# A change to a kernel

A Trainium2 kernel in raw Bass. Each change is traced through the code before it is run; then its result is given, and at the end why.

## The inputs

From the reference program:

~~~python
kernel_name = 'mk_vit_tower_cls_d2_tok_img1024_r4_02f7ba'
~~~

The reference program's inputs, by name, type and shape:

~~~text
x: float32 [64, 64, 64, 3]
cls_tok: float32 [1, 1, 256]
L0_tok_W: float32 [768, 256]
L0_attn_W_qkv: float32 [768, 256]
L0_attn_b_qkv: float32 [768]
L0_attn_W_out: float32 [256, 256]
L0_attn_b_out: float32 [256]
L0_ffn_in_proj_w: float32 [768, 256]
L0_ffn_in_proj_b: float32 [768]
L0_ffn_out_proj_w: float32 [256, 256]
L0_ffn_out_proj_b: float32 [256]
L0_ffn_gate_w: float32 [8, 256]
L0_ffn_gate_b: float32 [8]
L0_ffn_expert_w: float32 [8, 256, 256]
L0_ffn_expert_b: float32 [8, 256]
L0_ffn_ln1_w: float32 [256]
L0_ffn_ln1_b: float32 [256]
L0_ffn_ln2_w: float32 [256]
L0_ffn_ln2_b: float32 [256]
L1_attn_w_gate: float32 [256, 4]
L1_attn_w_q: float32 [256, 128]
L1_attn_w_k: float32 [4, 256, 128]
L1_attn_w_v: float32 [4, 256, 256]
L1_attn_w_gk1: float32 [4, 256, 16]
L1_attn_w_gk2: float32 [4, 16, 128]
L1_attn_b_gk: float32 [4, 128]
L1_attn_w_ks: float32 [256, 128]
L1_attn_w_vs: float32 [256, 256]
L1_attn_w_gk1s: float32 [256, 16]
L1_attn_w_gk2s: float32 [16, 128]
L1_attn_b_gks: float32 [128]
L1_attn_w_g: float32 [256, 256]
L1_attn_w_o: float32 [256, 256]
L1_attn_norm_w: float32 [64]
L1_ffn_Wr: float32 [256, 8]
L1_ffn_Wg: float32 [8, 256, 512]
L1_ffn_Wu: float32 [8, 256, 512]
L1_ffn_Wd: float32 [8, 512, 256]
L1_ffn_Sg: float32 [256, 512]
L1_ffn_Su: float32 [256, 512]
L1_ffn_Sd: float32 [512, 256]
~~~

## The kernel

This version passes the check below. Parts that the changes do not touch are left out, as marked.

~~~python
from contextlib import ExitStack
import concourse.bass as bass
from concourse import mybir
F32 = mybir.dt.float32
BF16 = mybir.dt.bfloat16
U32 = mybir.dt.uint32
ALU = mybir.AluOpType
ACT = mybir.ActivationFunctionType
AX = mybir.AxisListType
B, PATCHES, S = 64, 16, 17
E = 256
KC = E // 128
FEAT = 768
FC = FEAT // 128
SEQS = 7
TOK = SEQS * S
GROUPS = -(-B // SEQS)
PAIRS = GROUPS // 2
LAST_TOK = (B - (GROUPS - 1) * SEQS) * S
# ... lines 20 to 25 left out
NE1, FF = 8, 512
EPS = 1e-5
FAR = -1e30
GATE_NORM = 16.0
QSCALE1 = float(DK) ** -0.5
SLOTS_USED = CAP * SEQS
# ... lines 32 to 37 stand in the diff
def pair_blocks(parts, at):
    out = []
    for steps in parts:
        wide = SEQS * (steps[-1] + 1)
        out.append((at, wide))
# ... lines 43 to 51 left out
EG_AT = QS_AT + S * QH
# ... lines 53 to 55 left out
TILES = (2 * B * S + NE1 * 127) // 128
FULL = -(-B * S // 128)
REGION = FULL * 128
EW = 2 * KC * FF + (FF // 128) * E
PACKS = {
# ... lines 61 to 65 left out
    "l0f": [("w_gate0", KC * NE0), ("b_gate0", NE0), ("w_exp0", KC * NE0 * E), ("b_exp0", E),
            ("ln1_w", E), ("ln1_b", E), ("ln2_w", E), ("ln2_b", E)],
    "l1": [("w_gate1", KC * MEM), ("w_g", KC * E), ("wq", KC * 128), ("wks", KC * 128), ("wvs", KC * E),
           ("wk", KC * MEM * 128), ("wv", KC * MEM * E), ("bgk", DECAYS), ("upto", TOK), ("same", TOK), ("seq9", 1),
# ... lines 70 to 80 stand in the diff
FREED = 2
TAIL_TILES = 4
LEAD_TILES = 2
AHEAD = 4
WIDE = FF // 128 * TOK
def view(ap, off, *dims):
    return bass.AP(ap.tensor, ap.offset + off, [list(ap.ap[0])] + [list(d) for d in dims])
PLACES = {
    "pe": {
# ... lines 90 to 97 left out
        "route": (262.1, 299.8, 333.8),
# ... lines 99 to 162 left out
class Steps:
    def __init__(self, eng, sem):
        self.eng, self.sem, self.n = eng, sem, 0
    def mark(self, ins):
        ins.then_inc(self.sem, 1)
        self.n += 1
    def wait(self):
        self.eng.wait_ge(self.sem, self.n)
    def end(self):
        self.wait()
        self.eng.sem_clear(self.sem)
# ... lines 174 to 178 left out
        at = next(due[0][2], None)
# ... lines 180 to 189 left out
def all_groups(eng, name, begin, front, back, route, shared, once=lambda: None):
    at = PLACES[name]
# ... lines 192 to 194 left out
    r = lambda u, i, key="route": placed(at[key], route(u, i))
# ... lines 196 to 203 left out
def tower_kernel(nc, xp_d, packs_d, masks_d, experts_d, xs_d, y_d, out_d):
    with ExitStack() as ctx, ExitStack() as phase1:
        def keep(name, shape, dt=F32):
            return ctx.enter_context(nc.sbuf_tensor(name, shape, dt))
        def sb(name, shape, dt=F32):
            return phase1.enter_context(nc.sbuf_tensor(name, shape, dt))
        def sem(name):
            return ctx.enter_context(nc.semaphore(name))
# ... lines 212 to 218 stand in the diff
        used = 0
        for k, w in ARENA.items():
            pack[k] = arena[:, used:used + w]
            used += w
        area = sb("area", [128, AREA])
        pack["gk"] = area[:, 0:WIDTH["gk"]]
        xp = [pack["patches"][:, u * FC * TOK:(u + 1) * FC * TOK] for u in (0, 1)]
        C = {}
        for k, parts in PACKS.items():
            at = 0
            for name, w in parts:
                C[name] = pack[k][:, at:at + w]
# ... lines 231 to 243 stand in the diff
        xTs = two("xT_by_step", [128, KC * 128])
        vS = two("v_padded", [128, H0 * 32])
        rdT = two("rdenT", [128, 2 * TOK])
        cT = two("cT", [128, TOK])
        qS, kS = two("q_shared", [128, TOK]), two("k_shared", [128, TOK])
        vsh = two("v_shared", [128, E])
        gs = two("silu_g", [128, E])
        ohT = two("combineT", [128, PAIRM * TOK])
        qM = two("q_mem", [128, MEM * SLOT])
        kM = two("k_mem", [128, MEM * SLOT])
        vM = two("v_mem", [128, PAIRM * E])
        lgz = two("log_decay", [128, DECAYS])
        AbM = two("a_mem", [128, PAIRM * H1 * 128])
        AbS = two("a_shared", [128, H1 * TOK])
        st, mv, ve, rstd = two("st", [128, 6]), two("mv", [128, 2]), two("ve", [128, 1]), two("rstd", [128, 1])
        lg, d8, pr, pr4, mx8 = (two(n, [128, 8]) for n in ("lg", "d8", "pr", "pr4", "mx8"))
        ix = two("ix", [128, 8], U32)
        ixf = two("ixf", [128, 2])
        mxs, ssum, rsum = two("mxs", [128, 1]), two("ssum", [128, 1]), two("rsum", [128, 1])
        mxh = two("mxh", [128, H0])
        nbq = [sb(f"minus_bq{k}", [128, KC]) for k in (0, 1)]
        c0, c1, cw = two("c0", [128, 8]), two("c1", [128, 8]), two("cw", [128, 8])
        p12, rp = two("p12", [128, 1]), two("rp", [128, 1])
# ... lines 267 to 272 stand in the diff
        dA = [U[u][:, 0:SC] for u in (0, 1)]
        kPT = [U[u][:, SC:2 * SC] for u in (0, 1)]
        qT = [U[u][:, 2 * SC:2 * SC + 2 * TOK] for u in (0, 1)]
        pT = [U[u][:, SC:2 * SC] for u in (0, 1)]
# ... lines 277 to 289 left out
        x_landed = [sem(f"x_landed{u}") for u in (0, 1)]
        tok_used = [sem(f"tok_used{u}") for u in (0, 1)]
        landed = {k: sem(f"landed_{k}") for k in ("start", "small", "l0", "late")}
        out_stored = sem("out_stored")
        scattered = [sem(f"scattered{u}") for u in (0, 1)]
        xn_free = [sem(f"xn_free{u}") for u in (0, 1)]
        placed_rows = [sem(f"placed_rows{u}") for u in (0, 1)]
        chosen, counted_rows = sem("chosen"), sem("counted_rows")
        x_kept = [sem(f"x_kept{u}") for u in (0, 1)]
        own_r = sem("dve_route_step")
        cleared = sem("rows_cleared")
        (sh_gated, sh_upped, sh_logged, sh_low, sh_sig, sh_inner, sh_downed, sh_added, sh_act, sh_dve) = (sem(n) for n in (
            "sh_gated", "sh_upped", "sh_logged", "sh_low", "sh_sig", "sh_inner", "sh_downed", "sh_added", "sh_act", "sh_dve"))
        w_landed = sem("expert_weights_landed")
        pool_ready = sem("pool_ready")
        own_f = {e: sem(f"{e}_front_step") for e in ("dve", "act")}
        own_b = {e: sem(f"{e}_back_step") for e in ("dve", "act")}
        stats, rstd_ready, norm = (
            {"a": sem(f"{n}_begin"), "f": sem(f"{n}_front"), "b": sem(f"{n}_back")} for n in (
                "stats", "rstd_ready", "norm"))
        turned, turn_copied = ({"a": sem(f"{n}_begin"), "f": sem(f"{n}_front"), "b": sem(f"{n}_back")} for n in (
            "turned", "turn_copied"))
        projected, gate, logits, softmaxed = ({"f": sem(f"{n}_front"), "b": sem(f"{n}_back")} for n in (
            "projected", "gate", "logits", "softmaxed"))
        qkv, q_copied, k_split, v_copied = ([sem(f"{n}_{k}") for k in (0, 1)] for n in (
            "qkv", "q_copied", "k_split", "v_copied"))
        (scores, maxed, exped, p_turned, pt_act, pt_dve, rden, rden_copied, av, attended,
         res_ready, roped, experts, exp_read, c_ready, c_turned, c_copied, bias_ready) = (sem(n) for n in (
            "scores", "maxed", "exped", "p_turned", "pt_act", "pt_dve", "rden", "rden_copied", "av", "attended", "res_ready", "roped", "experts", "exp_read", "c_ready", "c_turned",
            "c_copied", "bias_ready"))
        bias_scaled = sem("bias_scaled")
        by_step, q_spread, fused, fuse_copied = (sem(n) for n in ("by_step", "q_spread", "fused", "fuse_copied"))
        (g_prod, sh_prod, vs_prod, sh_copied, routed, counted, onehot, weighted, gathered, xg_copied, oh_turned,
         oh_copied, qm_prod, qm_copied, vm_prod, z_prod, z_ready, lned, sig_in, sig_out,
         decays, exponents, sh_exponents, dexped_m, dexped, mem_prod, sh_pairs, a_prod, a_spread, om_prod, om_copied, o_prod, gated,
         rms_ms, rms_ready, gs_ready, gs_scaled, g_copied) = (sem(n) for n in (
# ... lines 326 to 337 left out
        UU = (0, 1)
# ... lines 339 to 341 left out
        def _(sp):
            sp.dma_start(pack["route"][:], packs_d["route"]).then_inc(landed["start"], 16)
            sp.dma_start(pack["tok"], packs_d["tok"]).then_inc(landed["start"], 16)
            for u in UU:
                sp.dma_start(xp[u], xp_d[u]).then_inc(x_landed[u], 16)
            sp.dma_start(pack["gk"][:LOW, :], packs_d["gk"][:LOW, :]).then_inc(landed["small"], 16)
            sp.dma_start(masks[:], masks_d).then_inc(landed["small"], 16)
# ... lines 349 to 359 stand in the diff
                    sp.dma_start(xp[u], xp_d[bass.ds(2 * i + 2 + u, 1)].rearrange("o p f -> (o p) f")).then_inc(x_landed[u], 16)
                for u in UU:
                    sp.wait_ge(scattered[u], i * 32 + 32)
                    sp.sem_inc(xn_free[u], 1)
            for u in UU:
                sp.wait_ge(tok_used[u], PAIRS)
            load_expert = lambda e: sp.dma_start(arena[:, e * EW:(e + 1) * EW], experts_d[:, e * EW:(e + 1) * EW])
            load_expert(0).then_inc(w_landed, 16)
            sp.wait_ge(w_landed, 16)
            sp.wait_ge(norm["b"], nth(PAIRS - 1, 0, LNB, 1))
            for e in range(1, EARLY):
                load_expert(e).then_inc(w_landed, 16)
            sp.wait_ge(dexped_m, nth(PAIRS - 1, 1, PAIRM, 1))
            sp.wait_ge(dexped, nth(PAIRS - 1, 2, SB, 1))
            for e in range(EARLY, EARLY + FREED):
                load_expert(e).then_inc(w_landed, 16)
            for u in UU:
                sp.wait_ge(scattered[u], PAIRS * 32)
        @block.tensor
        def _(pe):
            mm, tp = nc.tensor.matmul, nc.tensor.transpose
            pe.wait_ge(landed["start"], 32)
# ... lines 382 to 407 left out
            def begin(u, i):
# ... lines 409 to 423 left out
                pe.wait_ge(landed["l0"], 16)
# ... lines 425 to 428 left out
            def front(u, i):
                tk = tokens(u, i)
                for k in (0, 1):
# ... lines 432 to 445 left out
                    pe.wait_ge(landed["small"], 32)
# ... lines 447 to 493 left out
                pe.wait_ge(landed["late"], 32)
                pe.wait_ge(turn_copied["f"], nth(i, 2, TC, u))
                gate_product(u, tk, "w_gate0", NE0).then_inc(gate["f"], 1)
                for j in range(4):
# ... lines 498 to 505 left out
                    if j == 2:
                        yield
                        pe.wait_ge(c_ready, nth(i, 0, 1, u))
                        tp(PS[u][:NE0, 0, 128:128 + tk], cw[u][:tk, :], C["turner"][:tk, :tk]).then_inc(c_turned, 1)
                        yield
                        pe.wait_ge(c_copied, nth(i, 0, 1, u))
                        mm(PS[u][:tk, 0, 256:512], cT[u][:NE0, :tk], C["b_exp0"][:NE0, :], start=True, stop=True).then_inc(bias_ready, 1)
            def back(u, i):
# ... lines 514 to 518 left out
                pe.wait_ge(landed["late"], 32)
# ... lines 520 to 536 left out
                mm(PS[u][:tk, 0, 12:12 + MEM], C["same"][:tk, :tk], rt[u][:tk, :], start=True, stop=True).then_inc(counted, 1)
# ... lines 538 to 649 left out
                for hd in range(H1):
                    last = mm(PS[u][:tk, 2, hd * DV:(hd + 1) * DV], AbS[u][:TOK, hd * TOK:hd * TOK + tk],
# ... lines 652 to 659 left out
            def route(u, i):
# ... lines 661 to 663 left out
                turn(u, tk, "b", chunks(xn[u], tk), bank=1)
                yield
                pe.wait_ge(turn_copied["b"], nth(i, 2, TB, u))
                gate_product(u, tk, "w_r", NE1, at=2).then_inc(gate["b"], 1)
# ... lines 668 to 674 stand in the diff
                    if n == 0:
                        pe.wait_ge(w_landed, 16)
                        pe.wait_ge(placed_rows[0], PAIRS + 1)
                    pe.wait_ge(x_kept[n % 2], n // 2 + 2)
                    if n >= 2:
                        pe.wait_ge(sh_inner, n - 1)
                    for f in range(FF // 128):
                        for c in range(KC):
                            last = mm(PS[0][:, 3 * (n % 2), f * TOK:(f + 1) * TOK], w_up(0, c, f),
                                      xT_all[:, (c * GROUPS + n) * TOK:(c * GROUPS + n + 1) * TOK], start=(c == 0), stop=(c == KC - 1))
                    last.then_inc(sh_gated, 1)
                def upped(n):
                    if n >= 1:
                        pe.wait_ge(sh_inner, n)
                    for f in range(FF // 128):
                        for c in range(KC):
                            last = mm(PS[0][:, 1, f * TOK:(f + 1) * TOK], w_up(1, c, f),
                                      xT_all[:, (c * GROUPS + n) * TOK:(c * GROUPS + n + 1) * TOK], start=(c == 0), stop=(c == KC - 1))
                    last.then_inc(sh_upped, 1)
                def downed(n):
                    pe.wait_ge(sh_inner, n + 1)
                    if n >= 1:
                        pe.wait_ge(sh_added, n)
# ... lines 698 to 714 left out
            def once():
                pe.wait_ge(landed["small"], 32)
# ... lines 717 to 723 left out
        def _(act):
            A = nc.scalar.activation
            nc.scalar.preload_act_table_set("natural_log_exp_and_others")
            act.wait_ge(landed["l0"], 16)
            for k in (0, 1):
                A(nbq[k][:], C[f"bqk{k}"][:, 0:KC], ACT.Copy, scale=-float(D0) ** -0.5).then_inc(bias_scaled, 1)
# ... lines 730 to 747 left out
            def front(u, i):
                tk = tokens(u, i)
                own = Steps(act, own_f["act"])
                for k in (0, 1):
# ... lines 752 to 768 left out
                    A(view(pT[u][:tk], 0, [4 * TOK, 2], [TOK, 4], [1, tk]), view(PS[u][:tk, 0, :], 0, *turned_heads), ACT.Copy).then_inc(pt_act, 1)
# ... lines 770 to 774 left out
                    A(rd, rd, ACT.Exp, scale=-1.0).then_inc(rden_copied, 1)
# ... lines 776 to 781 left out
                A(cT[u][:NE0, :], PS[u][:NE0, 0, 128:128 + TOK], ACT.Copy).then_inc(c_copied, 1)
                own.end()
            def back(u, i):
# ... lines 785 to 798 left out
                A(view(xTs[u][:], 0, [128, KC], [SEQS, S], [1, seqs]), view(PS[u][:, 3, :], 0, [TOK, KC], [1, S], [S, seqs]),
                  ACT.Copy).then_inc(by_step, 1)
# ... lines 801 to 804 left out
                A(gs[u][:tk, :], PS[u][:tk, 1, 0:E], ACT.Copy).then_inc(g_copied, 1)
# ... lines 806 to 808 left out
                A(kS[u][:], PS[u][:, 2, TOK:2 * TOK], ACT.Copy).then_inc(sh_copied, 1)
                yield
                act.wait_ge(vs_prod, nth(i, 0, 1, u))
                A(vsh[u][:TOK, :], PS[u][:TOK, 3, 0:E], ACT.Copy).then_inc(sh_copied, 1)
# ... lines 813 to 817 left out
                A(xg[u][:], PS[u][:, 1, :], ACT.Copy).then_inc(xg_copied, 1)
                yield
                act.wait_ge(oh_turned, nth(i, 0, 1, u))
                A(ohT[u][:], PS[u][:, 3, 0:PAIRM * TOK], ACT.Copy).then_inc(oh_copied, 1)
# ... lines 822 to 824 left out
                A(kM[u][:], PS[u][:, 1, 256:512], ACT.Copy).then_inc(qm_copied, 1)
# ... lines 826 to 834 left out
                A(vM[u][:], PS[u][:, 2, :], ACT.Copy).then_inc(qm_copied, 1)
# ... lines 836 to 841 left out
                def sh_exp(b, bank):
                    lo, hi = S_BANKS[b]
                    act.wait_ge(sh_exponents, nth(i, b, SB, u))
                    A(U[u][:, lo:hi], PS[u][:, bank, 0:hi - lo], ACT.Exp, scale=1.0 / GATE_NORM).then_inc(dexped, 1)
# ... lines 846 to 857 left out
                A(oM[u][:], PS[u][:, 1, :], ACT.Copy).then_inc(om_copied, 1)
# ... lines 859 to 861 left out
            def route(u, i):
# ... lines 863 to 867 left out
            def shared():
                for n in range(TAIL_TILES):
# ... lines 870 to 874 left out
                    A(e, e, ACT.Exp, scale=-1.0).then_inc(sh_act, 1)
# ... lines 876 to 880 left out
            def once():
                act.wait_ge(fused, 1)
                for b in range(2):
                    A(wgk[:, b * 512:(b + 1) * 512], PS[1][:, b, :], ACT.Copy)
                A(wgk[:, 1024:GATES * KC * 128], PS[1][:, 2, 0:GATES * KC * 128 - 1024], ACT.Copy).then_inc(fuse_copied, 1)
            all_groups(act, "act", begin, front, back, route, shared, once)
        @block.gpsimd
        def _(pool):
            G = nc.gpsimd
            for u in UU:
                G.memset(vS[u][:], 0.0)
                G.memset(pr4[u][:], -1.0)
# ... lines 893 to 908 stand in the diff
            def begin(u, i):
                yield
                inverse_root(u, TOK, "a", nth(i, 0, 1, u))
            def front(u, i):
                tk = tokens(u, i)
                for k in (0, 1):
                    yield
                    pool.wait_ge(landed["l0"], 16)
# ... lines 917 to 920 left out
                    G.tensor_tensor(hb[u][:tk, :], (h, xa)[k][u][:tk, :], C[f"bo{k}"][:tk, :], ALU.add).then_inc(res_ready, 1)
# ... lines 922 to 927 left out
            def back(u, i):
# ... lines 929 to 934 left out
                pool.wait_ge(landed["late"], 32)
# ... lines 936 to 942 left out
                for p, steps in enumerate(S_PARTS):
# ... lines 944 to 947 left out
                    G.tensor_tensor(e, e, view(kS[u][:], 0, [0, len(steps)], [1, wide]), ALU.mult).then_inc(sh_pairs, 1)
                yield
                pool.wait_ge(landed["late"], 32)
                pool.wait_ge(gs_ready, nth(i, 0, 1, u))
                G.tensor_tensor(gs[u][:tk, :], gs[u][:tk, :], C["norm_w"][:tk, :], ALU.mult).then_inc(gs_scaled, 1)
                yield
                pool.wait_ge(rms_ms, nth(i, 0, 1, u))
                G.tensor_tensor(rs4[u][:tk, :], mse[u][:tk, :], roots[:tk, 0:4], ALU.pow).then_inc(rms_ready, 1)
                yield
                inverse_root(u, tk, "b", nth(i, 0, 1, u))
            def route(u, i):
                tk = tokens(u, i)
                yield
                pool.wait_ge(cleared, NE1 * 16)
                pool.wait_ge(placed_rows[u], i + 2)
                G.tensor_copy(view(xT_all[:], (2 * i + u) * TOK, [GROUPS * TOK, KC], [1, TOK]),
# ... lines 964 to 976 stand in the diff
                own.mark(V.bn_stats(st[u][:tk, :], src[u][:tk, :]))
                own.wait()
                own.mark(V.bn_aggr(mv[u][:tk, :], st[u][:tk, :]))
                own.wait()
                TS(ve[u][:tk, :], mv[u][:tk, 1:2], EPS, None, ALU.add).then_inc(stats[half], 1)
            def normalize(u, tk, half, src, dst):
                TS(dst[u][:tk, :], src[u][:tk, :], mv[u][:tk, 0:1], rstd[u][:tk, :], ALU.subtract, ALU.mult).then_inc(norm[half], 1)
            def weighted_norm(own, u, tk, value, src, dst, w, b):
                own.wait()
                own.mark(STT(src[u][:tk, :], src[u][:tk, :], mv[u][:tk, 0:1], C[w][:tk, :], ALU.subtract, ALU.mult))
                own.wait()
                dve.wait_ge(rstd_ready["f"], value)
                return STT(dst[u][:tk, :], src[u][:tk, :], rstd[u][:tk, :], C[b][:tk, :], ALU.mult, ALU.add)
            def top_two(own, u, tk, half, value, n, p):
                own.wait()
                own.mark(V.tensor_reduce(mxs[u][:tk, :], lg[u][:tk, 0:n], AX.X, ALU.max))
                own.wait()
                TS(d8[u][:tk, 0:n], lg[u][:tk, 0:n], mxs[u][:tk, :], None, ALU.subtract).then_inc(logits[half], 1)
# ... lines 995 to 1009 left out
            def split_keys(u, tk, i, k):
                yield
                dve.wait_ge(landed["l0"], 16)
# ... lines 1013 to 1035 left out
            def front(u, i):
# ... lines 1037 to 1039 left out
                for k in (0, 1):
# ... lines 1041 to 1043 left out
                    for b in range(4):
                        yield
                        dve.wait_ge(scores, nth(i, 4 * k + b, 8, u))
                        V.tensor_reduce(mxh[u][:tk, 4 * b:4 * b + 4], view(PS[u][:tk, b, :], 0, [TOK, 4], [1, tk]), AX.X, ALU.min).then_inc(maxed, 1)
# ... lines 1048 to 1075 left out
                    else:
                        yield
                        dve.wait_ge(landed["late"], 32)
                        weighted_norm(own, u, tk, nth(i, 1, ROOTS, u), xn, xa, "ln1_w", "ln1_b").then_inc(norm["f"], 1)
# ... lines 1080 to 1085 left out
                for j in range(4):
                    yield
                    for e in range(2):
# ... lines 1089 to 1096 left out
                        ins = STT(acc[u][:tk, :], PS[u][:tk, 1 + j % 3, e * E:(e + 1) * E], cw[u][:tk, 2 * j + e:2 * j + e + 1],
# ... lines 1098 to 1100 left out
                        else:
                            ins.then_inc(exp_read, 1)
# ... lines 1103 to 1113 left out
            def back(u, i):
# ... lines 1115 to 1117 left out
                def sigmoid(g, e):
                    yield
                    dve.wait_ge(sig_out, nth(i, 0, 2, u))
                    STT(e, g, 0.0, e, ALU.min, ALU.subtract).then_inc(sig_in, 1)
# ... lines 1122 to 1132 left out
                STT(rt[u][:tk, :], C["eight"][:tk, 0:MEM], ixf[u][:tk, 1:2], t9[u][:tk, :], ALU.is_equal, ALU.add).then_inc(routed, 1)
# ... lines 1134 to 1140 left out
                dve.wait_ge(landed["late"], 32)
# ... lines 1142 to 1150 left out
                TT(view(OH[u][:tk], 0, [SLOT, MEM], [1, SLOT]), view(C["iota64"][:tk], 0, [0, MEM], [1, SLOT]),
                   view(code[u][:tk], 0, [1, MEM], [0, SLOT]), ALU.is_equal).then_inc(onehot, 1)
# ... lines 1153 to 1159 left out
                STT(lgz[u][:], lgz[u][:], 0.0, az[u], ALU.min, ALU.subtract).then_inc(decays, 1)
# ... lines 1161 to 1196 left out
                TS(mse[u][:tk, :], ms[u][:tk, :], 1.0 / DV, EPS, ALU.mult, ALU.add).then_inc(rms_ms, 1)
# ... lines 1198 to 1206 left out
                TT(view(h_all[:tk], (2 * i + u) * E, [1, E]), h[u][:tk, :], PS[u][:tk, 1, 0:E], ALU.add)
# ... lines 1208 to 1211 left out
                normalize(u, tk, "b", h, xn)
                own.end()
            def route(u, i):
# ... lines 1215 to 1219 left out
                mark(V.tensor_copy(lg[u][:tk, :], PS[u][:tk, 0, 0:NE1]))
                yield from top_two(own, u, tk, "b", nth(i, 1, 2, u), NE1, pr)
                by_choice, by_expert = [NE1, 2], [1, NE1]
                chose2 = view(chose[u][:tk], 0, by_choice, by_expert)
# ... lines 1224 to 1241 stand in the diff
                own.end()
            def shared():
                for n in range(TAIL_TILES):
                    e, g = sh_e[n % 2], PS[0][:, 3 * (n % 2), 0:WIDE]
                    yield
                    dve.wait_ge(sh_logged, n + 1)
                    STT(e, g, 0.0, e, ALU.min, ALU.subtract).then_inc(sh_low, 1)
# ... lines 1249 to 1253 left out
                    TT(sh_h[n % 2], e, PS[0][:, 1, 0:WIDE], ALU.mult).then_inc(sh_inner, 1)
                    yield
                    dve.wait_ge(sh_downed, n + 1)
                    TT(h_all[:TOK, n, :], h_all[:TOK, n, :], PS[0][:TOK, 2, 0:E], ALU.add).then_inc(sh_added, 1)
# ... lines 1258 to 1278 stand in the diff
    row_landed, y_stored = [sem(f"row_landed{n}") for n in range(AHEAD)], [sem(f"y_stored{u}") for u in (0, 1)]
    (r_turned, r_copied, gated, upped, logged, lowered, sigmoided, multiplied, inner, i_turned, i_copied, downed, y_copied, y_added,
# ... lines 1281 to 1287 stand in the diff
            + [("shared", g) for g in range(TAIL_TILES + LEAD_TILES, GROUPS)])
    ALL = len(TILE)
    END = LEAD_TILES + TILES
    BANKS = FF // 128
    def rows_of(g):
        return min(TOK, B * S - g * TOK)
    def routed(t):
        return 0 <= t < ALL and TILE[t][0] == "routed"
    def is_shared(t):
        return 0 <= t < ALL and TILE[t][0] == "shared"
    def shared_until(t):
        return sum(is_shared(n) for n in range(t + 1))
    def inner_of(t, buf):
        if routed(t):
            return buf
        return view(buf, 0, [TOK, BANKS], [1, rows_of(TILE[t][1])])
    block = ctx.enter_context(nc.Block())
    @block.sync
# ... lines 1306 to 1324 stand in the diff
        sp.wait_ge(out_stored, GROUPS * 16)
    @block.tensor
    def _(pe):
        mm, tp = nc.tensor.matmul, nc.tensor.transpose
        def turn_rows(t):
            u, j = t % 2, TILE[t][1]
            pe.wait_ge(row_landed[j % AHEAD], (j // AHEAD + 1) * 16)
            if routed(t - 4):
                pe.wait_ge(y_copied, j - 3)
            tp(PS[u][:, 0, 0:128], xs[j % AHEAD][:, 0:128], C["turner"])
            tp(PS[u][:, 0, 128:256], xs[j % AHEAD][:, 128:256], C["turner"]).then_inc(r_turned, 1)
        def up(p, t, e_at):
            u, j = t % 2, TILE[t][1]
            if routed(t):
                pe.wait_ge(r_copied, j + 1)
                for c in range(KC):
                    last = mm(PS[u][:, 1 + p, :], xsT[u][:, c * 128:(c + 1) * 128],
# ... lines 1342 to 1350 left out
        def turn_inner(t):
            u = t % 2
            pe.wait_ge(inner, t + 1)
            if is_shared(t - 2):
                pe.wait_ge(y_added, shared_until(t - 2))
# ... lines 1356 to 1358 left out
        def down(t, e_at):
# ... lines 1360 to 1367 left out
            else:
                n = rows_of(j)
                pe.wait_ge(inner, t + 1)
                if is_shared(t - 2):
                    pe.wait_ge(y_added, shared_until(t - 2))
# ... lines 1373 to 1376 left out
        def expert_of(t):
# ... lines 1378 to 1380 left out
            if j == 0:
                pe.wait_ge(tables, 1)
                pe.wait_ge(w_landed, (NE1 + 1) * 16)
# ... lines 1384 to 1403 left out
    def _(act):
        A = nc.scalar.activation
# ... lines 1406 to 1409 left out
        def log_part(t):
            e = inner_of(t, eg[t % 2][:])
            act.wait_ge(astep, 2 * t + 1)
            A(e, e, ACT.Exp, scale=-1.0).then_inc(astep, 1)
# ... lines 1414 to 1419 left out
        def copy_inner(t):
            act.wait_ge(i_turned, TILE[t][1] + 1)
            A(hmT[t % 2][:], PS[t % 2][:, 3, :], ACT.Copy).then_inc(i_copied, 1)
        def copy_y(t):
            j = TILE[t][1]
# ... lines 1425 to 1431 stand in the diff
        log_part(0)
        sigmoid(0)
        for t in range(ALL):
            if t + 1 < ALL:
# ... lines 1436 to 1438 left out
            if t + 1 < ALL:
                log_part(t + 1)
                sigmoid(t + 1)
            if routed(t):
                copy_y(t)
# ... lines 1444 to 1458 stand in the diff
        TT, TS, STT = V.tensor_tensor, V.tensor_scalar, V.scalar_tensor_tensor
        n_steps = [0]
        def link(ins):
# ... lines 1462 to 1469 stand in the diff
        link(V.tensor_reduce(nt[T, :], view(over[T], 0, [FULL, NE1], [1, FULL]), AX.X, ALU.add))
        link(V.tensor_tensor_scan(tend[T, :], C["step_e"][T, :], nt[T, :], 0.0, ALU.mult, ALU.add))
        link(TS(moved[T, :], nt[T, :], -128.0, float(REGION), ALU.mult, ALU.add))
        link(TT(view(past[T], 0, [NE1, TILES], [1, NE1]), view(C["tile_no"][T], 0, [1, TILES], [0, NE1]),
                view(tend[T], 0, [0, TILES], [1, NE1]), ALU.is_ge))
        link(V.tensor_reduce(tef[T, :], view(past[T], 0, [NE1, TILES], [1, NE1]), AX.X, ALU.add))
        link(TT(view(steps_[T], 0, [NE1, TILES], [1, NE1 - 1]), view(past[T], 0, [NE1, TILES], [1, NE1 - 1]),
                view(moved[T], 0, [0, TILES], [1, NE1 - 1]), ALU.mult))
        link(V.tensor_reduce(trf[T, :], view(steps_[T], 0, [NE1, TILES], [1, NE1 - 1]), AX.X, ALU.add))
# ... lines 1479 to 1506 stand in the diff
            STT(e, inner_of(t, PS[t % 2][:, 1, :]), 0.0, e, ALU.min, ALU.subtract).then_inc(lowered, 1)
        def products(t):
            e = inner_of(t, eg[t % 2][:])
            dve.wait_ge(sigmoided, t + 1)
            TT(e, e, inner_of(t, PS[t % 2][:, 1, :]), ALU.mult).then_inc(multiplied, 1)
            dve.wait_ge(upped, t + 1)
            dve.wait_ge(multiplied, t + 1)
            TT(inner_of(t, hm[t % 2][:]), e, inner_of(t, PS[t % 2][:, 2, :]), ALU.mult).then_inc(inner, 1)
        def add_shared(t):
            g = TILE[t][1]
# ... lines 1517 to 1549 stand in the diff
        k, n = w.shape
        return w.reshape(k // 128, 128, n).transpose(1, 0, 2).reshape(128, -1)
    def row(v, n=128):
        return np.broadcast_to(v.reshape(1, -1), (n, v.size))
    def col(v):
        return v.reshape(-1, 128).T
    tok = np.arange(TOK)
    seq, pos = tok // S, tok % S
    a = {}
    a["w_tok"] = rows(inp["L0_tok_W"])
# ... lines 1560 to 1563 left out
    q, k, v = (w[:, j].reshape(E, E).T for j in range(3))
    strips = np.arange(H0).reshape(4, 2, 2).transpose(1, 0, 2).reshape(-1)
    by_strip = (strips[:, None] * D0 + np.arange(D0)).reshape(-1)
# ... lines 1567 to 1599 left out
    def window(parts, rows, beyond):
        step, who = np.arange(rows) // SEQS, np.arange(rows) % SEQS
        cols = []
        for steps in parts:
            key = np.arange(SEQS * (steps[-1] + 1))
            for t in steps:
                w = np.zeros((beyond + 1, key.size), f)
                w[:rows] = (step[:, None] > key[None] // SEQS) & (step[:, None] <= t) & (who[:, None] == key[None] % SEQS)
                w[beyond] = key // SEQS > t
                cols.append(w)
        return np.concatenate(cols, 1)
    a["window_m"] = np.tile(window(M_PARTS, SLOTS_USED, SLOT - 1), (2, 1))
    a["window_s"] = window(S_PARTS, TOK, TOK)
    a["w_o"], a["norm_w"] = rows(inp["L1_attn_w_o"]), row(np.tile(inp["L1_attn_norm_w"], H1))
# ... lines 1614 to 1617 left out
    a["iota64"] = row(np.arange(1, SLOT + 1, dtype=f))
    a["hsel"] = (np.arange(128)[:, None] // DK == np.arange(H1)[None]).astype(f)
    a["bmask9"] = ((np.arange(128) % SLOT % SEQS)[:, None] == np.arange(3 * SEQS)[None] % SEQS).astype(f)
    a["bmask17"] = (np.arange(128)[:, None] % SEQS == np.arange(SEQS)[None]).astype(f)
# ... lines 1622 to 1628 stand in the diff
    a["tile_no"] = row(np.arange(TILES, dtype=f))
    a["tile_row"] = row(np.arange(TILES, dtype=f) * 128)
    out = {}
    for k, parts in PACKS.items():
        p = np.zeros((128, WIDTH[k]), f)
        at = 0
# ... lines 1635 to 1640 left out
def kernel(**inputs):
# ... lines 1642 to 1648 left out
    xt = np.zeros((GROUPS * SEQS, S, FEAT), x.dtype)
    xt[:B, 1:] = x
    xt = xt.reshape(GROUPS, TOK, FC, 128).transpose(0, 3, 2, 1).reshape(GROUPS, 128, FC * TOK)
    tok = np.arange(TOK)
    same = tok[:, None] // S == tok[None] // S
    masks = np.zeros((128, 2 * TOK + 128), np.float32)
# ... lines 1655 to 1658 left out
    ew = np.zeros((128, SLOTS, EW), np.float32)
    for n, (shared, routed) in enumerate((("Sg", "Wg"), ("Su", "Wu"))):
        w = np.concatenate([inp[f"L1_ffn_{shared}"][None], inp[f"L1_ffn_{routed}"]])
        ew[:, :, n * KC * FF:(n + 1) * KC * FF] = w.reshape(SLOTS, KC, 128, FF).transpose(2, 0, 1, 3).reshape(128, SLOTS, KC * FF)
    w = np.concatenate([inp["L1_ffn_Sd"][None], inp["L1_ffn_Wd"]])
    ew[:, :, 2 * KC * FF:] = w.reshape(SLOTS, 4, 128, E).transpose(2, 0, 1, 3).reshape(128, SLOTS, 4 * E)
    nc = bacc.Bacc("TRN2", target_bir_lowering=False, num_devices=1)
# ... lines 1666 to 1672 stand in the diff
    return r.results[0]["out_0_dram"].reshape(B, S, E)
~~~

## The check

Each version is built for the chip and then run in the instruction-level simulator with its race detector on. The run must end, and the outputs must be finite and agree with the reference within bounds. A version can fail by a data race, a semaphore race, a deadlock, NaN or inf, wrong values, a read of memory that it has not written, or a refusal by the build. The simulator fills memory that was never written with NaN and refuses most reads of bytes that still belong to an earlier tile.

## Change 1, to the kernel above

~~~diff
--- before.py
+++ after.py
@@ -32,6 +32,8 @@
 DECAYS = (PAIRM + 1) * 128
 GATES = MEM + 1
 QH = SEQS * H1
+MARKS = 5
+DW, DROW, W1, ROW1, FIRST = range(E, E + MARKS)
 M_PARTS = [range(3 * p, 3 * p + 3) for p in range(CAP // 3)]
 S_PARTS = [range(0, 5), range(5, 9), range(9, 13), range(13, S)]
 MP, SP = len(M_PARTS), len(S_PARTS)
@@ -70,11 +72,12 @@
            ("iota64", SLOT), ("window_m", MCOLS), ("window_s", DALL - DM), ("hsel", H1),
            ("bmask9", 3 * SEQS), ("bmask17", SEQS), ("w_o", KC * E), ("w_r", KC * NE1), ("norm_w", E)],
 }
-PACKS["route"] = [("turner", 128), ("tri", TOK), ("ones", TOK), ("eight", NE1), ("step_e", NE1),
+PACKS["route"] = [("turner", 128), ("tri", TOK), ("ones", 128), ("row_marks", 3 * MARKS), ("eight", NE1), ("step_e", NE1),
                   ("fills", FULL), ("tile_no", TILES), ("tile_row", TILES)]
 PACKS["gk"] = [("wgk1T", GATES * E), ("wgk2", GATES * 128)]
 WIDTH = {k: sum(w for _, w in v) for k, v in PACKS.items()}
 SLOTS = 1 + NE1
+DUMMY = 2 * B * S
 ARENA = {"tok": WIDTH["tok"], "patches": 2 * FC * TOK, "l0": WIDTH["l0"], "l0f": WIDTH["l0f"], "area0": AREA,
          "l1": WIDTH["l1"]}
 EARLY = sum(w for k, w in ARENA.items() if k != "l1") // EW
@@ -212,7 +215,6 @@
         PS = [ctx.enter_context(nc.psum_tensor(f"ps{u}", [128, 4, 512], F32)) for u in (0, 1)]
         pack = {"route": keep("pack_route", [128, WIDTH["route"]])}
         h_all = keep("h_all", [128, GROUPS, E])
-        picked = keep("picked", [128, GROUPS * 6])
         held = keep("held", [128, NE1])
         xT_all = keep("xT_all", [128, KC * GROUPS * TOK])
         arena = keep("arena", [128, SLOTS * EW])
@@ -231,13 +233,14 @@
                 at += w
         masks = sb("masks", [128, 2 * TOK + 128], BF16)
         identb = masks[:, 2 * TOK:]
-        zeros = sb("zeros", [128, E])
+        blank = sb("blank_row", [128, E + MARKS])
         wgk = sb("gate_weights", [128, GATES * KC * 128])
         roots = sb("roots", [128, 4])
         def two(name, shape, dt=F32):
             return [sb(f"{name}{u}", shape, dt) for u in (0, 1)]
         h = two("h", [128, E])
-        xn = two("xn", [128, E])
+        xn_row = two("xn_row", [128, E + MARKS])
+        xn = [t[:, 0:E] for t in xn_row]
         xa = two("xa", [128, E])
         hb = two("hb", [128, E])
         xT = two("xT", [128, 4 * TOK])
@@ -267,6 +270,7 @@
         rt, w2, t9, s1, vd, code = (two(n, [128, 4]) for n in ("rt", "w2", "t9", "s1", "vd", "code"))
         ms, mse, rs4 = (two(n, [128, 4]) for n in ("ms", "mse", "rs4"))
         chose, both, place = two("chose", [128, 2 * NE1]), two("both", [128, NE1]), two("place", [128, NE1])
+        pc, psum, rps = two("pc", [128, 2]), two("psum", [128, 1]), two("rps", [128, 1])
         row_f, row_u = two("row_f", [128, 2]), two("row_u", [128, 2], U32)
         U = [pack["area0"], area]
         SC = H0 * TOK
@@ -349,11 +353,11 @@
             sp.dma_start(pack["l0"], packs_d["l0"]).then_inc(landed["l0"], 16)
             for k in ("l0f", "l1"):
                 sp.dma_start(pack[k], packs_d[k]).then_inc(landed["late"], 16)
-            sp.wait_ge(pool_ready, 1)
+            sp.wait_ge(pool_ready, 3)
             sp.wait_ge(landed["late"], 32)
             for e in range(NE1):
                 sp.dma_start(xs_d[e * REGION:(e + 1) * REGION, :].rearrange("(p n) e -> p n e", p=128),
-                             view(zeros[:], 0, [0, FULL], [1, E])).then_inc(cleared, 16)
+                             view(blank[:], 0, [0, FULL], [1, E + MARKS])).then_inc(cleared, 16)
             with sp.Fori(0, PAIRS - 1) as i:
                 for u in UU:
                     sp.wait_ge(tok_used[u], i + 1)
@@ -668,7 +672,7 @@
                 yield
                 pe.wait_ge(chosen, nth(i, 0, 1, u))
                 mm(PS[u][:tk, 0, 16:16 + NE1], C["tri"][:tk, :tk], both[u][:tk, :], start=True, stop=True)
-                mm(PS[u][:TOK, 0, 24:24 + NE1], C["ones"][:tk, :TOK], both[u][:tk, :], start=True, stop=True).then_inc(counted_rows, 1)
+                mm(PS[u][:, 0, 24:24 + NE1], C["ones"][:tk, :], both[u][:tk, :], start=True, stop=True).then_inc(counted_rows, 1)
             def shared():
                 w_up = lambda p, c, f: arena[:, (p * KC + c) * FF + f * 128:(p * KC + c) * FF + (f + 1) * 128]
                 def gated(n):
@@ -893,16 +897,18 @@
                 G.memset(AbM[u][:], 0.0)
                 G.memset(AbS[u][:], 0.0)
             G.memset(roots[:], -0.5)
-            G.memset(picked[:], 0.0)
             for u in UU:
                 G.memset(xTs[u][:], 0.0)
-            G.memset(zeros[:], 0.0).then_inc(pool_ready, 1)
+            G.memset(blank[:, 0:E], 0.0).then_inc(pool_ready, 1)
             G.memset(held[:], -1.0).then_inc(pool_ready, 1)
+            pool.wait_ge(landed["start"], 32)
+            for n, t in enumerate((blank, *xn_row)):
+                G.tensor_copy(t[:, E:], C["row_marks"][:, n * MARKS:(n + 1) * MARKS]).then_inc(pool_ready, 1)
             for u in UU:
                 pool.sem_inc(xn_free[u], 1)
                 pool.sem_inc(placed_rows[u], 1)
                 pool.sem_inc(x_kept[u], 1)
-            pool.wait_ge(pool_ready, 2)
+            pool.wait_ge(pool_ready, 5)
             def inverse_root(u, tk, half, value):
                 pool.wait_ge(stats[half], value)
                 G.tensor_tensor(rstd[u][:tk, :], ve[u][:tk, :], roots[:tk, 0:1], ALU.pow).then_inc(rstd_ready[half], 1)
@@ -964,13 +970,13 @@
                               view(xT[u][:], 2 * TOK, [TOK, KC], [1, TOK])).then_inc(x_kept[u], 1)
                 for j in (0, 1):
                     G.indirect_dma_start(xs_d, bass.IndirectOffsetOnAxis(row_u[u][:tk, j:j + 1], 0),
-                                         xn[u][:tk, :], None).then_inc(scattered[u], 16)
+                                         xn_row[u][:tk, :], None).then_inc(scattered[u], 16)
             all_groups(pool, "pool", begin, front, back, route, lambda: ())
         @block.vector
         def _(dve):
             V = nc.vector
             TT, TS, STT = V.tensor_tensor, V.tensor_scalar, V.scalar_tensor_tensor
-            dve.wait_ge(pool_ready, 2)
+            dve.wait_ge(pool_ready, 5)
             dve.wait_ge(landed["start"], 32)
             def statistics(own, u, tk, half, src):
                 own.wait()
@@ -1224,18 +1230,23 @@
                 mark(TT(chose2, view(C["eight"][:tk], 0, [0, 2], by_expert), view(ixf[u][:tk], 0, [1, 2], [0, NE1]), ALU.is_equal))
                 wait()
                 TT(both[u][:tk, :], chose[u][:tk, 0:NE1], chose[u][:tk, NE1:2 * NE1], ALU.add).then_inc(chosen, 1)
-                V.tensor_copy(view(picked[:tk], (2 * i + u) * 6, [1, 2]), ixf[u][:tk, :])
-                V.tensor_copy(view(picked[:tk], (2 * i + u) * 6 + 2, [1, 2]), mx8[u][:tk, 0:2])
+                V.tensor_copy(xn_row[u][:tk, FIRST:FIRST + 1], ixf[u][:tk, 0:1])
+                mark(V.tensor_copy(pc[u][:tk, :], mx8[u][:tk, 0:2]))
                 yield
                 dve.wait_ge(counted_rows, nth(i, 0, 1, u))
+                wait()
+                TS(xn_row[u][:, ROW1:ROW1 + 1], xn_row[u][:, ROW1:ROW1 + 1], float(4 * TOK), None, ALU.add)
+                mark(STT(psum[u][:tk, :], pc[u][:tk, 0:1], 1e-20, pc[u][:tk, 1:2], ALU.add, ALU.add))
                 mark(TT(place[u][:tk, :], held[:tk, :], PS[u][:tk, 0, 16:16 + NE1], ALU.add))
                 wait()
-                mark(TT(held[:TOK, :], held[:TOK, :], PS[u][:TOK, 0, 24:24 + NE1], ALU.add))
+                mark(V.reciprocal(rps[u][:tk, :], psum[u][:tk, :]))
+                mark(TT(held[:], held[:], PS[u][:, 0, 24:24 + NE1], ALU.add))
                 mark(TT(chose2, chose2, view(place[u][:tk], 0, [0, 2], by_expert), ALU.mult))
                 wait()
+                TT(xn_row[u][:tk, W1:W1 + 1], pc[u][:tk, 1:2], rps[u][:tk, :], ALU.mult)
+                STT(xn_row[u][:tk, DW:DW + 1], pc[u][:tk, 0:1], pc[u][:tk, 1:2], rps[u][:tk, :], ALU.subtract, ALU.mult)
                 mark(V.tensor_reduce(row_f[u][:tk, :], chose2, AX.X, ALU.add))
                 wait()
-                V.tensor_copy(view(picked[:tk], (2 * i + u) * 6 + 4, [1, 2]), row_f[u][:tk, :])
                 mark(STT(row_f[u][:tk, :], ixf[u][:tk, :], float(REGION), row_f[u][:tk, :], ALU.mult, ALU.add))
                 wait()
                 V.tensor_copy(row_u[u][:tk, :], row_f[u][:tk, :]).then_inc(placed_rows[u], 1)
@@ -1258,21 +1269,19 @@
             all_groups(dve, "dve", begin, front, back, route, shared)
         block_ctx.close()
         phase1.close()
-        expert_phase(nc, ctx, PS, C, arena, w_landed, h_all, xT_all, picked, held, sh_added, out_stored, experts_d, xs_d, y_d, out_d)
-def expert_phase(nc, ctx, PS, C, arena, w_landed, h_all, xT_all, picked, held, shared_added, out_stored, experts_d, xs_d, y_d, out_d):
+        expert_phase(nc, ctx, PS, C, arena, w_landed, h_all, xT_all, held, sh_added, out_stored, experts_d, xs_d, y_d, out_d)
+def expert_phase(nc, ctx, PS, C, arena, w_landed, h_all, xT_all, held, shared_added, out_stored, experts_d, xs_d, y_d, out_d):
     def sb(name, shape, dt=F32):
         return ctx.enter_context(nc.sbuf_tensor(name, shape, dt))
     def sem(name):
         return ctx.enter_context(nc.semaphore(name))
-    GE = GROUPS * NE1
-    rows = sb("token_rows", [128, 2 * GROUPS * E])
-    oh = [sb(f"oh{k}", [128, GE]) for k in (0, 1)]
-    psum_, wgt = sb("p_sum", [128, GROUPS]), [sb(f"wgt{k}", [128, GROUPS]) for k in (0, 1)]
-    over, nt, tend, begins, moved = sb("over", [128, NE1 * FULL]), *(sb(n, [128, NE1]) for n in ("nt", "tend", "begins", "moved"))
-    posf, posu = sb("posf", [128, 2 * GROUPS]), sb("posu", [128, 2 * GROUPS], U32)
+    rows = sb("token_rows", [128, GROUPS * 2 * E])
+    over, nt, tend, moved = sb("over", [128, NE1 * FULL]), *(sb(n, [128, NE1]) for n in ("nt", "tend", "moved"))
+    tno, first = sb("tile_expert", [128, TILES]), sb("is_first", [128, 2 * TILES])
+    weight_row, row_no = sb("weight_and_row", [128, 2 * TILES]), sb("row_no", [128, TILES], U32)
     past, tef, teu = sb("past", [128, TILES * NE1]), sb("tef", [128, TILES]), sb("teu", [128, TILES], mybir.dt.int32)
     steps_, trf, tru = sb("row_steps", [128, TILES * NE1]), sb("tile_row_f", [128, TILES]), sb("tile_row_u", [128, TILES], mybir.dt.int32)
-    xs = [sb(f"xs{n}", [128, E]) for n in range(AHEAD)]
+    xs = [sb(f"xs{n}", [128, E + MARKS]) for n in range(AHEAD)]
     xsT, eg, hm, hmT, y = ([sb(f"{n}{u}", [128, w]) for u in (0, 1)]
                                for n, w in (("xsT", E), ("ex", FF), ("hm2", FF), ("hmT2", FF), ("y", E)))
     tables = sem("tables")
@@ -1281,7 +1290,8 @@
      dstep, astep) = (sem(n) for n in (
         "r_turned", "r_copied", "tile_gated", "upped", "logged", "lowered", "sigmoided", "multiplied", "inner", "i_turned",
         "i_copied", "downed", "y_copied", "y_added", "dve_link", "act_link"))
-    fetched = [sem(f"fetched{p}") for p in range(-(-GROUPS // 4))]
+    fetched = [sem(f"fetched{p}") for p in (0, 1)]
+    row_marked = sem("row_marked")
     summed = sem("summed")
     UU = (0, 1)
     TILE = ([("shared", TAIL_TILES + n) for n in range(LEAD_TILES)] + [("routed", j) for j in range(TILES)]
@@ -1306,19 +1316,18 @@
     def _(sp):
         def load(j):
             if j >= AHEAD:
-                sp.wait_ge(r_turned, j - AHEAD + 1)
+                sp.wait_ge(row_marked, j - AHEAD + 1)
             at = sp.value_load(tru[0:1, j:j + 1], min_val=0, max_val=NE1 * REGION - 128)
             sp.dma_start(xs[j % AHEAD][:], xs_d[bass.ds(at, 128), :]).then_inc(row_landed[j % AHEAD], 16)
-        def store(j):
-            sp.wait_ge(y_copied, j + 1)
-            sp.dma_start(y_d[j * 128:(j + 1) * 128, :], y[j % 2][:]).then_inc(y_stored[j % 2], 16)
         sp.wait_ge(tables, 1)
-        for j in range(AHEAD):
+        for j in range(TILES):
             load(j)
-        for j in range(TILES):
-            if j + AHEAD < TILES:
-                load(j + AHEAD)
-            store(j)
+        for u in UU:
+            sp.wait_ge(y_stored[u], (TILES - u + 1) // 2 * 16)
+        for g in range(GROUPS):
+            at, n = 2 * g * TOK, rows_of(g)
+            sp.dma_start(rows[:n, g * 2 * E:(g + 1) * 2 * E],
+                         y_d[at:at + 2 * n, :].rearrange("(t k) e -> t (k e)", k=2)).then_inc(fetched[g // 5], 16)
         for g in range(GROUPS):
             sp.wait_ge(summed, g + 1)
             sp.dma_start(out_d[g * TOK:g * TOK + rows_of(g), :], h_all[:rows_of(g), g, :]).then_inc(out_stored, 16)
@@ -1425,7 +1434,8 @@
             act.wait_ge(downed, t + 1)
             if j >= 2:
                 act.wait_ge(y_stored[j % 2], j // 2 * 16)
-            A(y[j % 2][:], PS[t % 2][:, 0, 256:512], ACT.Copy).then_inc(y_copied, 1)
+            act.wait_ge(row_marked, j + 1)
+            A(y[j % 2][:], PS[t % 2][:, 0, 256:512], ACT.Copy, scale=weight_row[:, 2 * j:2 * j + 1]).then_inc(y_copied, 1)
         for e in range(EARLY + FREED, NE1 + 1):
             act.dma_start(arena[:, e * EW:(e + 1) * EW], experts_d[:, e * EW:(e + 1) * EW]).then_inc(w_landed, 16)
         abs_part(0)
@@ -1444,15 +1454,10 @@
     @block.gpsimd
     def _(pool):
         G = nc.gpsimd
-        pool.wait_ge(tables, 2)
-        for u in UU:
-            pool.wait_ge(y_stored[u], (TILES - u + 1) // 2 * 16)
-        for g in range(GROUPS):
-            n = rows_of(g)
-            for k in (0, 1):
-                at = (2 * g + k) * E
-                G.indirect_dma_start(rows[:n, at:at + E], None, y_d,
-                                     bass.IndirectOffsetOnAxis(posu[:n, k * GROUPS + g:k * GROUPS + g + 1], 0)).then_inc(fetched[g // 4], 16)
+        for j in range(TILES):
+            pool.wait_ge(y_copied, j + 1)
+            G.indirect_dma_start(y_d, bass.IndirectOffsetOnAxis(row_no[:, j:j + 1], 0),
+                                 y[j % 2][:], None).then_inc(y_stored[j % 2], 16)
     @block.vector
     def _(dve):
         V = nc.vector
@@ -1462,8 +1467,7 @@
             ins.then_inc(dstep, 1)
             n_steps[0] += 1
             dve.wait_ge(dstep, n_steps[0])
-        T = slice(0, TOK)
-        g_of, e_of = [1, GROUPS], [GROUPS, NE1]
+        T = slice(0, 128)
         dve.wait_ge(shared_added, TAIL_TILES)
         link(TT(view(over[T], 0, [FULL, NE1], [1, FULL]), view(held[T], 0, [1, NE1], [0, FULL]),
                 view(C["fills"][T], 0, [0, NE1], [1, FULL]), ALU.is_gt))
@@ -1479,28 +1483,18 @@
         link(TT(trf[T, :], trf[T, :], C["tile_row"][T, :], ALU.add))
         link(TS(trf[T, :], trf[T, :], float(NE1 * REGION - 128), None, ALU.min))
         link(V.tensor_copy(tru[T, :], trf[T, :]))
-        link(TS(tef[T, :], tef[T, :], float(NE1 - 1), 1.0, ALU.min, ALU.add))
-        link(TS(tef[T, :], tef[T, :], float(EW), None, ALU.mult))
+        link(TS(tno[T, :], tef[T, :], float(NE1 - 1), None, ALU.min))
+        link(TS(tef[T, :], tno[T, :], 1.0, float(EW), ALU.add, ALU.mult))
         V.tensor_copy(teu[T, :], tef[T, :]).then_inc(tables, 1)
-        def weights_and_places():
-            link(TT(psum_[T, :], view(picked[T], 2, [6, GROUPS]), view(picked[T], 3, [6, GROUPS]), ALU.add))
-            link(TS(psum_[T, :], psum_[T, :], 1e-20, None, ALU.add))
-            link(V.reciprocal(psum_[T, :], psum_[T, :]))
-            link(TT(begins[T, :], tend[T, :], nt[T, :], ALU.subtract))
-            link(TS(begins[T, :], begins[T, :], 128.0, None, ALU.mult))
-            for k in (0, 1):
-                at = slice(k * GROUPS, (k + 1) * GROUPS)
-                link(TT(wgt[k][T, :], view(picked[T], 2 + k, [6, GROUPS]), psum_[T, :], ALU.mult))
-                link(TT(view(oh[k][T], 0, g_of, e_of), view(C["eight"][T], 0, [0, GROUPS], [1, NE1]),
-                        view(picked[T], k, [6, GROUPS], [0, NE1]), ALU.is_equal))
-                link(TT(view(oh[k][T], 0, g_of, e_of), view(oh[k][T], 0, g_of, e_of), view(begins[T], 0, [0, GROUPS], [1, NE1]), ALU.mult))
-                link(V.tensor_reduce(posf[T, at], view(oh[k][T], 0, g_of, e_of), AX.X, ALU.add))
-                link(TT(posf[T, at], posf[T, at], view(picked[T], 4 + k, [6, GROUPS]), ALU.add))
-            V.tensor_copy(posu[T, :], posf[T, :]).then_inc(tables, 1)
         def copy_rows(t):
-            u = t % 2
-            dve.wait_ge(r_turned, TILE[t][1] + 1)
+            u, j = t % 2, TILE[t][1]
+            x = xs[j % AHEAD]
+            dve.wait_ge(r_turned, j + 1)
             V.tensor_copy(xsT[u][:], PS[u][:, 0, 0:256]).then_inc(r_copied, 1)
+            pair = slice(2 * j, 2 * j + 2)
+            link(STT(first[:, pair], view(x[:], FIRST, [0, 2]), tno[:, j:j + 1], x[:, DW:DROW + 1], ALU.is_equal, ALU.mult))
+            link(TT(weight_row[:, pair], first[:, pair], x[:, W1:ROW1 + 1], ALU.add))
+            V.tensor_copy(row_no[:, j:j + 1], weight_row[:, 2 * j + 1:2 * j + 2]).then_inc(row_marked, 1)
         def lower(t):
             e = inner_of(t, eg[t % 2][:])
             dve.wait_ge(logged, t + 1)
@@ -1517,33 +1511,35 @@
             n = rows_of(g)
             dve.wait_ge(downed, t + 1)
             TT(h_all[:n, g, :], h_all[:n, g, :], PS[t % 2][:n, 3, 0:E], ALU.add).then_inc(y_added, 1)
-        def weigh(g):
+        def sum_up(g):
             n = rows_of(g)
-            dve.wait_ge(fetched[g // 4], 32 * min(4, GROUPS - g // 4 * 4))
-            add = lambda k: STT(h_all[:n, g, :], rows[:n, (2 * g + k) * E:(2 * g + k + 1) * E], wgt[k][:n, g:g + 1], h_all[:n, g, :], ALU.mult, ALU.add)
-            link(add(0))
-            add(1).then_inc(summed, 1)
+            dve.wait_ge(fetched[g // 5], 5 * 16)
+            if g >= TAIL_TILES + LEAD_TILES:
+                dve.wait_ge(y_added, LEAD_TILES + g - TAIL_TILES - LEAD_TILES + 1)
+            for k in (0, 1):
+                ins = TT(h_all[:n, g, :], h_all[:n, g, :], rows[:n, (2 * g + k) * E:(2 * g + k + 1) * E], ALU.add)
+                if k == 0:
+                    link(ins)
+            ins.then_inc(summed, 1)
         for t in (0, 1):
             if routed(t):
                 copy_rows(t)
         lower(0)
         products(0)
-        weighed = 0
+        done = 0
         for t in range(ALL):
             if routed(t + 2):
                 copy_rows(t + 2)
             if t + 1 < ALL:
                 lower(t + 1)
                 products(t + 1)
+            while done < 4 * (t - END - 1):
+                sum_up(done)
+                done += 1
             if is_shared(t):
                 add_shared(t)
-            if t == LEAD_TILES + 4:
-                weights_and_places()
-            if t == ALL - 1:
-                dve.wait_ge(y_added, shared_until(t))
-            while weighed < GROUPS and (t == ALL - 1 or weighed < 4 * (t - END - 1)):
-                weigh(weighed)
-                weighed += 1
+        for g in range(done, GROUPS):
+            sum_up(g)
 def _pack_arrays(inp, np):
     f = np.float32
     def rows(w):
@@ -1622,7 +1618,13 @@
     a["w_r"] = rows(inp["L1_ffn_Wr"])
     a["turner"] = np.eye(128, dtype=f)
     a["tri"] = (tok[:, None] <= tok[None]).astype(f)
-    a["ones"] = np.ones((TOK, TOK), f)
+    a["ones"] = np.ones((TOK, 128), f)
+    lane = np.arange(128, dtype=f)
+    zero, one = np.zeros(128, f), np.ones(128, f)
+    marks = [np.stack([zero, zero, zero, DUMMY + lane, zero], 1)]
+    for u in (0, 1):
+        marks.append(np.stack([zero, -one, zero, 2 * (lane + u * TOK) + 1 - 4 * TOK, zero], 1))
+    a["row_marks"] = np.concatenate(marks, 1)
     a["eight"] = row(np.arange(NE1, dtype=f))
     a["step_e"] = row(np.ones(NE1, f))
     a["fills"] = row(np.arange(FULL, dtype=f) * 128 - 1)
@@ -1666,7 +1668,7 @@
     arrays = {"in_patches": np.ascontiguousarray(xt), "in_masks": masks, "in_experts": ew.reshape(128, SLOTS * EW), **{f"in_{k}": v for k, v in packs.items()}}
     aps = {k: nc.dram_tensor(k, a.shape, mybir.dt.from_np(a.dtype), kind="ExternalInput").ap() for k, a in arrays.items()}
     out = nc.dram_tensor("out_0_dram", (B * S, E), F32, kind="ExternalOutput").ap()
-    xs_d = nc.dram_tensor("expert_rows", (NE1 * REGION, E), F32, kind="Internal").ap()
+    xs_d = nc.dram_tensor("expert_rows", (NE1 * REGION, E + MARKS), F32, kind="Internal").ap()
     y_d = nc.dram_tensor("expert_out", (TILES * 128, E), F32, kind="Internal").ap()
     tower_kernel(nc, aps["in_patches"], {k: aps[f"in_{k}"] for k in PACKS}, aps["in_masks"], aps["in_experts"], xs_d, y_d, out)
     r = run(nc, [arrays], core_ids=[0])
~~~

### Trace

1. The hunks, in order:
   - MARKS=5 names columns 256..260 (DW, DROW, W1, ROW1, FIRST).
   - Pack "route" widens `ones` to 128 and gains `row_marks`; DUMMY=2176.
   - `picked` goes, `zeros` becomes `blank` [128,261], `xn` becomes a slice of `xn_row`, and pc, psum, rps are new.
   - SP waits `pool_ready` 3 and clears xs_d rows of 261.
   - The PE count matmul writes 128 partitions.
   - Pool copies the marks (`pool_ready` 5) and scatters `xn_row`.
   - DVE `route` writes marks and weights.
   - Expert phase: new tables; SP loads gated by `row_marked`; linear fetches; ACT scales y; Pool scatters y into y_d; `copy_rows` builds `weight_row` and `row_no`; `sum_up` replaces `weigh`.
   - Host packs: `ones`, `row_marks`, xs_d width.

2. `pool_ready`: the blank memset gives 1, held 2, then the copies for blank, xn_row0 and xn_row1 give 3, 4, 5. SP's wait for 3 therefore includes both blank writes, since all increments come from Pool, whose queue the Trainium skill calls strict FIFO. Pool waits `landed["start"]` 32 before reading `row_marks`, and the two start DMAs total 32. DVE waits 5. Closed.

3. Marks: does ROW1 give the right y row? The initial value is `2 * (lane + u * TOK) + 1 - 4 * TOK`, and every trip adds 4·119=476. At i=0, u=0, lane 0 it is 1. At i=2, u=1, lane 3 it is 2·(3+119)+1+952=1197; the token is 5·119+3=598 and 2·598+1=1197. The last trip, i=4, u=1, lane 16 gives 2·(16+119)+1+1904=2175, the last real row. With DROW=-1 the first choice takes 2·token. All correct.

4. `route` on DVE: pc is marked and waited before the `psum` STT, which computes (pc0+1e-20)+pc1. psum is marked and waited before `reciprocal`; rps is marked and waited before W1 and DW. W1=pc1/sum and DW=(pc0-pc1)/sum, so DW+W1=pc0/sum. The ROW1 write has no mark of its own, but later marked instructions on the in-order DVE queue and the wait for them precede the next use. Pool scatters after `placed_rows`, incremented by the last DVE instruction.

5. Could these mark writes hit an earlier scatter still reading `xn_row[u]`? The scatter of trip i-1 is waited by SP (`scattered` i*32, its `i*32+32` one trip earlier), which raises `xn_free`. The consumer wait is left out, but `normalize(u, tk, "b", h, xn)` of trip i precedes `route` and writes the same row, so it needs that guard; nothing printed changes it.

6. Count matmul: lhsT [tk,128] gives 128 partitions, columns 24..31 of bank 0. Columns 16..23 keep their data, because a later first matmul clears bits, not data. `held` is memset on all 128 partitions and updated on all, so `T = slice(0, 128)` reads initialised bytes. The `place` read of held is marked and waited before held is rewritten.

7. Space: phase-1 and route growth is about 47 words against 60 removed with `picked`. The expert phase drops oh, psum, wgt, begins and pos.

8. Tables: tno=min(tef,7) and tef=(tno+1)*EW, each linked; the copy of tef to teu raises `tables`. TILES=(2176+1016)//128=24, so y_d has 3072 rows; dummy rows 2176..2303 lie inside. Unused tiles walk on in expert 7's region, blank rows barring more than 1024 tokens there.

9. `copy_rows(t)`: it waits `r_turned` j+1, and PE waited `row_landed` before the transpose, so reading xs marks is ordered. first and weight_row are linked; `row_no` then raises `row_marked`. SP reload of slot j%4 waits `row_marked` j-3, for example j=4 waits 1, after both the PE and DVE reads of tile 0. ACT waits `row_marked` j+1 before reading `weight_row` as a [128,1] scale, which the skill allows an ACTIVATE to take. Pool gets row_no through `y_copied`.

10. y buffers: ACT at j=2 waits `y_stored[0]` 16, and at j=23 `y_stored[1]` 11·16=176, so scatters with one semaphore never overlap. SP waits 12·16 on both before fetching. The fetch for g=9 reads 2142..2175, and all 2176 rows get written. Each `fetched` semaphore collects 5·16=80, matching DVE's wait.

11. Do the y scatters collide? The clear view "(p n) e" puts DUMMY+p on nine consecutive DRAM rows, so blank lanes in one tile repeat indices, and tiles j and j+1 may both write dummy rows while in flight. The skill warns that repeated indices keep one writer's data. Here every such value is weight 0 (DW=W1=0) times a finite y, and rows from 2176 up are never read. The values are harmless. Whether the detector resolves concrete indices does not show. The passing code already issues two unordered scatters into xs_d, but with distinct rows, so this remains the open risk. Real rows are unique per token and choice.

12. `sum_up` schedule: END=26, ALL=30. At t=28 g=0..3 run, at t=29 g=4..7, then 8 and 9 after the loop. Could DVE block for ever at t=28 on fetched? That needs routed tiles up to t=25, whose DVE work ended earlier; SP and Pool need nothing later from DVE. At t=29, g=7 waits `y_added` 4, with five adds issued (t=0,1,26,27,28). g=9 waits 6 after the sixth add. No cycle.

13. g=4 and 5 lack an explicit `y_added` wait; is the h_all read ordered? PE's tiles 2 and 3 wait `y_added` 1 and 2, and DVE's `downed` wait at t=26 follows those. Closed. `tables` now receives one increment; Pool's wait for 2 went along with it.

14. Forecast: arithmetic, counts and schedule hold. The riskiest new access is the y_d scatter with shared dummy rows, closed for values by zero weights and unread rows, though a strict detector could still report it. A pass is expected, with a data race as the main alternative.

Verdict before the run: it passes the check (chance of passing: 70 in 100).

### Result

The version failed with a data race.

~~~text
RaceCondition: Single-core race (core 0)
WRITE(expert_out) without proper synchronization with prior op WRITE(expert_out) that updates y_stored1 to 160, but this WRITE only waited on y_stored1 >= 144. Both are SDMA packets (numbered per (queue, engine) ring, over the whole run, in the order their producers registered them): prior is packets on SWDGE queue 0 (qPoolDynamic) engines 14,15 (#39 on engine 0); current is packet #40 on SWDGE queue 0 (qPoolDynamic) engine 0: one is a single packet on engine 0 and the other is sprayed over several engines, of which that one is not known to move, alone, the bytes both touch, so no ring positio [cut]
Prior Instruction I-6954 :  PL DMACopy out=[dt.float32@expert_out_set:[[256, 3072], [1, 256]]] in=[dt.float32@y1_set:[[256, 128], [1, 256]], dt.uint32@row_no_set+19:[[24, 128], [1, 1]], R[Pool_last_index_6952]] queue=qPoolDynamic mode=Copy oob_is_err=True cce_op=AluOpType.bypass single_packet=False ant_dge_precooked=False  update:S[y_stored1]+=16
Current Instruction I-6958 :  PL DMACopy out=[dt.float32@expert_out_set:[[256, 3072], [1, 256]]] in=[dt.float32@y0_set:[[256, 128], [1, 256]], dt.uint32@row_no_set+20:[[24, 128], [1, 1]], R[Pool_last_index_6956]] queue=qPoolDynamic mode=Copy oob_is_err=True cce_op=AluOpType.bypass single_packet=False ant_dge_precooked=False  update:S[y_stored0]+=16
~~~

## Trying a fix

Step 11 left this open. Scatters j=19 (I-6954, `y_stored1` to 160) and j=20 (I-6958, having waited only for 144) write shared dummy rows of `expert_out`. Pool must await each scatter's full count before the next; the packet description is cut.

~~~diff
--- before.py
+++ after.py
@@ -1457,4 +1457,6 @@
         for j in range(TILES):
             pool.wait_ge(y_copied, j + 1)
+            if j >= 1:
+                pool.wait_ge(y_stored[(j - 1) % 2], ((j - 1) // 2 + 1) * 16)
             G.indirect_dma_start(y_d, bass.IndirectOffsetOnAxis(row_no[:, j:j + 1], 0),
                                  y[j % 2][:], None).then_inc(y_stored[j % 2], 16)
~~~

Scatter 20 now waits for `y_stored[1]` at 160, the full completion of scatter 19, and each earlier scatter is ordered in the same way. The awaited DMA is already issued, so the wait adds no cycle, and ACT's and SP's counts stay as they are. The remaining risk is a fault in the linear fetches or `sum_up`, which the stopped run had not reached; their counts agree. Chance of passing: 87 in 100.

The patched version passed the check.

The pass bears out that the missing order between consecutive scatters was the fault; the patched version was not run on a chip. The wait cures it but gives up all overlap between scatters, including pairs that share no row. The claim "Pool must await each scatter's full count" is too strong: dummy rows distinct by tile parity would also do, since rows 2304 to 3071 of `y_d` are free. The message names no row, so "shared dummy rows" is inferred.

## Why change 1 failed

The Trainium skill's DMA page gives the deciding rule: a common queue does not order a DMA's writes after an earlier DMA's writes, and a wait for the earlier one's full completion count does. Before the change SP stored each tile to `y_d[j * 128:(j + 1) * 128, :]`, disjoint rows, so waits between tiles of one parity were enough. Only the check should object: real rows are unique, blank lanes write zero, and no fetch reads past row 2175. Repeated dummy indices inside one scatter remain.

The trace in hindsight. Step 11 reached the fault: "tiles j and j+1 may both write dummy rows while in flight". It then called the values harmless and left the detector as "the open risk"; step 14 closed it for values "by zero weights and unread rows" and forecast a pass, with a data race as the main alternative. The check counts unordered writes of two DMAs to the same bytes as a failure whatever they hold, so harmless values were no answer to its question.

The earlier `xs_d` scatters gave no cover, since those rows are distinct, as the step itself said. What could be shown from the code is that an overlap is possible: `view(blank[:], 0, [0, FULL], [1, E + MARKS])` repeats one mark over nine rows, 128 rows per tile do not divide by nine, and by step 8 unused tiles walk on through blank rows of expert 7's region.

Step 10's count is right, but it does not order neighbouring tiles, which use different semaphores. The counts of steps 7, 10 and 12 hold: 47 words of growth, fetched 80, ALL=30, `y_added` 4 and 6.

To carry over. When a store becomes a scatter through an index column with dummy rows, check whether two scatters in flight together can name one row; zero data does not satisfy a race check.
